# A change to a kernel

A Trainium2 kernel in raw Bass. Each change is traced through the code before it is run; then its result is given, and at the end why.

## The inputs

The reference program's inputs, by name, type and shape:

~~~text
x: float32 [3072, 128]
adj: float32 [3072, 3072]
L0_gnn_w_h: float32 [384, 128]
L0_gnn_w_hf: float32 [256, 128]
L0_gnn_wq: float32 [2, 128, 128]
L0_gnn_wk: float32 [2, 128, 128]
L0_gnn_wv: float32 [2, 128, 128]
L0_gnn_ffn_w: float32 [2, 128, 128]
L0_gnn_ffn_b: float32 [2, 128]
L1_gnn_W0: float32 [3, 128, 128]
L1_gnn_b0: float32 [128]
L1_gnn_W1: float32 [3, 128, 128]
L1_gnn_b1: float32 [128]
~~~

## The kernel

This version passes the check below. Parts that the changes do not touch are left out, as marked.

~~~python
from contextlib import ExitStack
import concourse.bass as bass
from concourse import mybir
P = 128
F32 = mybir.dt.float32
F32R = mybir.dt.float32r
BF16 = mybir.dt.bfloat16
U32 = mybir.dt.uint32
ALU = mybir.AluOpType
ACT = mybir.ActivationFunctionType
AX_X = mybir.AxisListType.X
N = 3072
TW = 512
TILES = N // TW
BLOCKS = N // P
BPT = TW // P
CH = 2
CW = CH * TW
CHUNKS = BLOCKS // CH
RAWS = 6
SPLITS = 4
HEADS = 2
DH = P // HEADS
LAYERS = 2
SLOTS = 3
BANKS = 8
TOP = 3
GATHERS = 10
POOL_MIXES = 18
CREDIT = 1
KB = 1024
def tile(t, shift=0):
    return bass.ds((t + shift) * TW, TW)
def cols(ap, n=P):
    return ap.rearrange("p (j k) -> p j k", k=n)
def gnn_kernel(nc, x_rows_d, x_cols_d, adj_t, w_h, w_hf, wq, wk, wv, ffn_w, ffn_b, cheb_w, cheb_b, out):
    with ExitStack() as ctx:
        def sb(name, width, dt=F32):
            return ctx.enter_context(nc.sbuf_tensor(name, [P, width], dt))
        def sem(name):
            return ctx.enter_context(nc.semaphore(name))
        def sems(name, n):
            return [sem(f"{name}{i}") for i in range(n)]
        ps = ctx.enter_context(nc.psum_tensor("ps", [P, BANKS * TW], F32))
        def bank(k):
            return ps[:, k * TW:(k + 1) * TW]
        plane_x = sb("plane_x", N)
        plane_y = sb("plane_y", N + TW)
        wh_s = sb("wh_s", 3 * P)
        whf_s = sb("whf_s", 2 * P)
        wq_s = sb("wq_s", LAYERS * P)
        wk_s = sb("wk_s", LAYERS * P)
        wv_s = sb("wv_s", LAYERS * P)
# ... lines 54 to 61 left out
        sum_stage = sb("sum_stage", TW)
        y_stage = sb("y_stage", TW)
        relu_stage = sb("relu_stage", TW)
        exp_stage = sb("exp_stage", TW)
        turn_stage = sb("turn_stage", TW)
# ... lines 67 to 70 left out
        squares = sb("squares", BLOCKS)
        inv_norm = sb("inv_norm", BLOCKS)
# ... lines 73 to 81 left out
        def at(name, kb, width, dt=F32):
            return nc.alloc_sbuf_tensor_at(name, [P, width], dt, offset=base + kb * KB)
        k_split = [[at(f"k_split{b}{h}", 36 * b + 12 * h, N, F32R) for h in range(HEADS)] for b in range(LAYERS)]
        v_rows = [at(f"v_rows{b}", 36 * b + 24, N) for b in range(LAYERS)]
# ... lines 86 to 94 left out
        y_rows = at("y_rows", 0, N)
        unit_hi, unit_lo = at("unit_hi", 12, N, F32R), at("unit_lo", 24, N, F32R)
# ... lines 97 to 107 left out
        y_dram = nc.dram_tensor("y_scratch", [N, P], F32)
# ... lines 109 to 117 left out
        agg_kept, gate_ready, gate_relu, gated = sem("agg_kept"), sem("gate_ready"), sem("gate_relu"), sem("gated")
        h2_ready, y0_kept, y0_cols = sem("h2_ready"), sem("y0_kept"), sem("y0_cols")
        kv_ready, k0_hi, k0_lo, v0_kept = sem("kv_ready"), sem("k0_hi"), sem("k0_lo"), sem("v0_kept")
        scores_ready, tanh_done, probs_used = sem("scores_ready"), sem("tanh_done"), sem("probs_used")
        att_kept = sem("att_kept")
        side_ready, side_done = sem("side_ready"), sem("side_done")
        relu_kept, k_hi_kept, q_hi_kept = sem("relu_kept"), sem("k_hi_kept"), sem("q_hi_kept")
        y_squared = sem("y_squared")
        y_out, x_again = sem("y_out"), sem("x_again")
        sum_eps, fl_kept = sem("sum_eps"), sem("fl_kept")
        unit_staged, unit_turned = sem("unit_staged"), sem("unit_turned")
        unit_hi_kept, unit_lo_kept = sem("unit_hi_kept"), sem("unit_lo_kept")
        block_staged, cos_ready, cos_kept = sem("block_staged"), sem("cos_ready"), sem("cos_kept")
        exp_done, top_done, index_done = sem("exp_done"), sem("top_done"), sem("index_done")
        gathered = sems("gathered", BLOCKS)
# ... lines 133 to 148 left out
            x1_turned: CREDIT, x1_cols: CREDIT, a_turned: CREDIT, a_cols_kept: CREDIT, a_lo_kept: CREDIT,
            h_staged: CREDIT, h_turned: CREDIT, h_lo_kept: CREDIT, out_free: CREDIT,
        }
        def job_f(b, tau):
            return 2 + 4 * tau if b == 0 else 27 + 3 * tau
        first_q = [0, 22]
        last_f0 = 23
        block = ctx.enter_context(nc.Block())
        def chunk_no(n_pass, t, c):
            return CHUNKS * TILES * n_pass + c + t * CHUNKS
        def split_no(n_pass, t, c):
            whole = n_pass > 1 or (n_pass == 1 and not (isinstance(t, int) and t == 0))
            return chunk_no(n_pass, t, c) - (CHUNKS if whole else 0)
        def tile_done(n_pass, tau):
            return SPLITS + CHUNKS * (TILES * n_pass + 1) + tau * CHUNKS
        def is_kept(n_pass, c):
            return n_pass > 0 and c == CHUNKS - 1
        def raw_chunk(n_pass, t, c):
            if is_kept(n_pass, c):
                return adj_kept[:, bass.ds(t * CW, CW)]
            return (raws_front if n_pass == 0 else raws_cheb)[c % RAWS][:, :]
        def loads_before(n_pass, c):
            last = CHUNKS - 1 - c % RAWS == CHUNKS - RAWS
            per_tile = CHUNKS // RAWS
            if n_pass == 0 or not last:
                return per_tile * TILES * n_pass + c // RAWS, per_tile
            return per_tile * TILES + (per_tile - 1) * TILES * (n_pass - 1), per_tile - 1
        def wait_chunk(engine, n_pass, t, c):
            before, per_tile = loads_before(n_pass, c)
            if not is_kept(n_pass, c):
                engine.wait_ge(adj_in[c % RAWS], 16 * (before + 1) + t * (16 * per_tile))
            elif n_pass == 1:
                engine.wait_ge(kept_in, 16 + t * 16)
        @block.sync
        def _(sp):
            def load(n_pass, t, c):
                if n_pass == 1 and isinstance(t, int) and RAWS <= t * CHUNKS + c < RAWS + CHUNKS:
                    sp.wait_ge(chunk_used, SPLITS + chunk_no(n_pass, t, c) - RAWS + 1)
                else:
                    sp.wait_ge(lo_kept, split_no(n_pass, t, c) + 1)
                sp.dma_start(raw_chunk(n_pass, t, c), adj_t[:, bass.ds(t * (BLOCKS * TW) + c * CW, CW)]).then_inc(
                    kept_in if is_kept(n_pass, c) else adj_in[c % RAWS], 16)
            sp.dma_start(wh_s[:, :], w_h).then_inc(loaded_first, 16)
            for t in range(TILES):
                sp.dma_start(plane_x[:, t * TW:(t + 1) * TW], x_cols_d[:, t * TW:(t + 1) * TW]).then_inc(x_in[t], 16)
            sp.dma_start(xh[:, :, 0:P], cols(x_rows_d)).then_inc(rows_in, 16)
            for n_pass in range(1 + 2 * LAYERS):
                if n_pass == 1:
                    sp.wait_ge(y_out, 16)
                    sp.wait_ge(unit_staged, TILES)
                if n_pass == 1:
                    for c in range(2 * CHUNKS):
                        if c == CHUNKS - 1:
                            sp.wait_ge(index_done, 2 + BLOCKS)
                            sp.wait_ge(exp_done, 2 + BLOCKS)
                        load(n_pass, c // CHUNKS, c % CHUNKS)
                with sp.Fori(2 if n_pass == 1 else 0, TILES) as t:
# ... lines 206 to 209 left out
        def _(pool):
# ... lines 211 to 215 left out
            pool.affine_select(out=ident[:, :], in_=ident[:, :], compare_op=ALU.not_equal, fill=1.0, base=0,
                               pattern=[[-1, P]], channel_multiplier=1).then_inc(ident_set, 1)
            pool.memset(plane_y[:, N:N + TW], 0.0).then_inc(consts_set, 1)
            def inv_root(dst, src, width):
                return pool.tensor_tensor(out=dst, in0=src, in1=half_power[:, 0:1].to_broadcast([P, width]),
                                          op=ALU.pow)
            pool.wait_ge(consts_set, 2)
            pool.wait_ge(uc_summed, BLOCKS // 2)
            inv_root(inv_norm[:, :], squares[:, :], BLOCKS).then_inc(norm_kept, 1)
            pool.wait_ge(side_done, job_f(1, TILES - 1) + 2)
            pool.dma_start(y_dram[:, :].rearrange("(j p) d -> p j d", p=P), cols(y_rows[:, :])).then_inc(y_out, 16)
            pool.wait_ge(sum_eps, 1)
            inv_root(inv_norm[:, :], squares[:, :], BLOCKS).then_inc(fl_kept, 1)
            mixes = 0
            pool.wait_ge(y_out, 16)
            for j in range(BLOCKS + 8):
                q = (j - 11) // BPT
                if (j - 11) % BPT == 0 and 0 <= q < TILES:
                    pool.wait_ge(ln_var, q + 1)
                    inv_root(inv_std[:, :], var_eps[:, :], BPT).then_inc(ln_power, 1)
                if j < BLOCKS:
                    pool.wait_ge(index_done, 2 + j + 1)
# ... lines 238 to 273 left out
        def _(act):
# ... lines 275 to 277 left out
            def copy(dst, src):
                return act.activation(dst, src, ACT.Copy)
# ... lines 280 to 294 left out
            def gate_relu_of(tau):
                act.wait_ge(gate_ready, 2 * tau + CREDIT + 1)
                act.wait_ge(y0_kept, CREDIT + tau)
                act.activation(relu_stage[:, :], ps[:, tile(tau)], ACT.Relu).then_inc(gate_relu, 1)
            def y0_of(tau):
                act.wait_ge(y0_kept, CREDIT + tau + 1)
                copy(plane_y[:, tile(tau)], y_stage[:, :]).then_inc(y0_cols, 1)
            def kv0_of(tau):
                act.wait_ge(kv_ready, 2 * tau + CREDIT + 1)
                for h in range(HEADS):
                    copy(k_split[0][h][0:DH, tile(tau)], bank(7)[h * DH:(h + 1) * DH, :]).then_inc(k0_hi, 1)
                act.wait_ge(kv_ready, 2 * tau + CREDIT + 2)
                copy(v_rows[0][:, tile(tau)], ps[:, tile(tau)]).then_inc(v0_kept, 1)
# ... lines 308 to 319 left out
                        y0_of(t - 1)
                    if c == 11:
                        kv0_of(t - 1)
            gate_relu_of(TILES - 1)
            y0_of(TILES - 1)
            kv0_of(TILES - 1)
            def relu_of(b, tau, job):
                act.wait_ge(side_ready, job + 1)
                act.activation(relu_stage[:, :], bank(7), ACT.Relu, bias=ffnb_s[:, b:b + 1]).then_inc(relu_kept, 1)
            def k_hi_of(tau, job):
                act.wait_ge(side_ready, job + 1)
                for h in range(HEADS):
                    copy(k_split[1][h][0:DH, tile(tau)], bank(7)[h * DH:(h + 1) * DH, :]).then_inc(k_hi_kept, 1)
            def q_hi_of(t, job):
                act.wait_ge(side_ready, job + 1)
                for h in range(HEADS):
                    for z in range(2):
                        copy(q_hi[h][z * DH:(z + 1) * DH, tile(t)],
                             bank(7)[h * DH:(h + 1) * DH, :]).then_inc(q_hi_kept, 1)
            def tanh_tile(b, t, after):
                for g in range(BLOCKS):
                    s = g % SLOTS
                    act.wait_ge(scores_ready, BLOCKS * (TILES * b + t) + g + 1)
                    act.wait_ge(probs_used, BLOCKS * (TILES * b + t) + g + 1)
                    act.activation(probs[s], ps[:, HEADS * s * TW:HEADS * (s + 1) * TW], ACT.Tanh).then_inc(
                        tanh_done, 1)
                    after(g)
            for b in range(LAYERS):
                q_hi_of(0, first_q[b])
                def first(g):
                    if b and g == 5:
                        relu_of(0, TILES - 1, last_f0)
                    if b and g == 9:
                        k_hi_of(TILES - 1, last_f0 + 1)
                    if g == 18:
                        q_hi_of(1, 1 if b == 0 else last_f0 + 3)
                tanh_tile(b, 0, first)
                with act.Fori(1, TILES) as t:
                    def later(g):
                        f = job_f(b, t - 1)
                        if g == 5:
                            relu_of(b, t - 1, f)
                        if b == 0 and g == 9:
                            k_hi_of(t - 1, f + 1)
                        if g == 18:
                            q_hi_of(t + 1, f + (3 if b == 0 else 2))
                    tanh_tile(b, t, later)
                if b == 0:
                    act.dma_start(plane_x[:, :], x_rows_d).then_inc(x_again, 16)
            relu_of(1, TILES - 1, job_f(1, TILES - 1))
            for t in range(TILES):
                act.wait_ge(unit_turned, t + 1)
                copy(unit_hi[:, t * TW:(t + 1) * TW], bank(t)).then_inc(unit_hi_kept, 1)
            def stage_block(j, i):
                for z, unit in enumerate((unit_hi, unit_lo)):
                    ins = copy(block_split[i][:, z * P:(z + 1) * P], unit[:, bass.ds(j * P, P)].bitcast(F32))
                ins.then_inc(block_staged, 1)
            def cos_block(q, i, last=False):
                for n in range(TILES):
                    u = TILES * i + n
# ... lines 380 to 390 left out
            def top_exp(q):
                act.wait_ge(top_done, BPT * q + BPT)
                act.activation(cols(weight_e[:, :], TOP)[:, bass.ds(BPT * q, BPT), :],
                               cols(top_v[:, :], 8)[:, bass.ds(BPT * q, BPT), 0:TOP], ACT.Exp).then_inc(weight_exp, 1)
            def diff_exp(q):
                act.wait_ge(weight_diff, q + 1)
                w = weight_e[:, bass.ds(q * (BPT * TOP), BPT * TOP)]
                act.activation(w, w, ACT.Exp).then_inc(weight_exp, 1)
            def cos_tile(q, last=False):
                for i in range(BPT):
                    cos_block(q, i, last)
                    if i == 0:
                        top_exp(q - 1)
                    if i == 1:
                        diff_exp(q - 1)
            act.wait_ge(unit_lo_kept, 1)
            stage_block(0, 0)
            stage_block(1, 1)
            for i in range(BPT):
# ... lines 410 to 415 left out
            def a_stage_of(b, tau):
                act.wait_ge(chunk_used, tile_done(1 + 2 * b, tau))
                act.wait_ge(a_turned, CREDIT + TILES * b + tau)
                act.wait_ge(a_cols_kept, CREDIT + TILES * b + tau)
                copy(sum_stage[:, :], ps[:, tile(tau)]).then_inc(a_staged, 1)
            def a_hi_of(b, tau):
                act.wait_ge(a_turned, CREDIT + TILES * b + tau + 1)
                copy(a_hi[:, tile(tau)], bank(6)).then_inc(a_hi_kept, 1)
            def pos_of(b, tau):
                act.wait_ge(chunk_used, tile_done(2 + 2 * b, tau))
                act.wait_ge(h_staged, CREDIT + TILES * b + tau)
                act.activation(relu_stage[:, :], ps[:, tile(tau)], ACT.Relu, bias=chebb_s[:, b:b + 1]).then_inc(pos_kept, 1)
            def exp_of(b, tau):
                act.wait_ge(neg_kept, TILES * b + tau + 1)
                act.activation(exp_stage[:, :], exp_stage[:, :], ACT.Exp).then_inc(exp_kept, 1)
            def h_hi_of(tau):
                act.wait_ge(h_turned, CREDIT + tau + 1)
                copy(z_hi[:, tile(tau)], bank(6)).then_inc(h_hi_kept, 1)
# ... lines 434 to 466 left out
        def _(pe):
            def adj_chunk(n_pass, t, c, zh, zl, his, los):
                pe.wait_ge(lo_kept, RAWS + split_no(n_pass, t, c) + 1)
                hi, lo = his[c % SPLITS], los[c % SPLITS]
                for i in range(CH):
                    j = c * CH + i
                    zj = slice(j * P, (j + 1) * P)
                    part = slice(i * TW, (i + 1) * TW)
                    dst = ps[:, tile(t)]
                    pe.matmul(dst, zh[:, zj], hi[:, part], start=(j == 0), stop=False)
                    pe.matmul(dst, zh[:, zj], lo[:, part], start=False, stop=False)
                    mm = pe.matmul(dst, zl[:, zj], hi[:, part], start=False, stop=(j == BLOCKS - 1))
                mm.then_inc(chunk_used, 1)
# ... lines 480 to 486 left out
            def turn(dst, src):
                for q in range(BPT):
                    mm = pe.transpose(dst[:, q * P:(q + 1) * P], src[:, q * P:(q + 1) * P], ident[:, :])
                return mm
# ... lines 491 to 513 left out
            def gate_of(tau):
                pe.wait_ge(agg_kept, tau + 1)
                pe.matmul(ps[:, tile(tau)], wh_s[:, P:2 * P], plane_x[:, tile(tau)], start=True, stop=False)
                pe.matmul(ps[:, tile(tau)], whf_s[:, 0:P], sum_stage[:, :], start=False, stop=True).then_inc(
                    gate_ready, 1)
                pe.wait_ge(k0_lo, 2 * tau + CREDIT)
                pe.matmul(bank(7), whf_s[:, P:2 * P], sum_stage[:, :], start=True, stop=True).then_inc(gate_ready, 1)
            def h2_of(tau):
                pe.wait_ge(gate_relu, tau + 1)
                pe.matmul(ps[:, tile(tau)], wh_s[:, 2 * P:3 * P], plane_x[:, tile(tau)], start=True,
                          stop=True).then_inc(h2_ready, 1)
            def kv0_of(tau):
                pe.wait_ge(y0_kept, CREDIT + tau + 1)
                pe.matmul(bank(7), wk_s[:, 0:P], y_stage[:, :], start=True, stop=True).then_inc(kv_ready, 1)
                for q in range(BPT):
                    mm = pe.matmul(ps[:, bass.ds(tau * TW + q * P, P)], y_stage[:, q * P:(q + 1) * P], wv_s[:, 0:P],
                                   start=True, stop=True)
                mm.then_inc(kv_ready, 1)
# ... lines 532 to 550 left out
                    if c == 9:
                        kv0_of(t - 1)
                    adj_chunk(0, t, c, *front)
            gate_of(TILES - 1)
            h2_of(TILES - 1)
            kv0_of(TILES - 1)
            def score(b, t, g):
                pe.wait_ge(tanh_done, BLOCKS * (TILES * b + t) + g + 1)
                for h in range(HEADS):
                    dst = bank(HEADS * (g % SLOTS) + h)
                    kb = k_split[b][h][:, g * P:(g + 1) * P]
                    pe.matmul(dst, kb, q_hi[h][:, tile(t)], start=True, stop=False)
                    mm = pe.matmul(dst, kb, q_lo[h][:, tile(t)], start=False, stop=True)
                mm.then_inc(scores_ready, 1)
            def weigh(b, t, g):
                pe.wait_ge(tanh_done, SLOTS + BLOCKS * (TILES * b + t) + g + 1)
                for h in range(HEADS):
                    mm = pe.matmul(bank(6)[h * DH:(h + 1) * DH, :],
                                   v_rows[b][:, g * P + h * DH:g * P + (h + 1) * DH],
                                   probs[g % SLOTS][:, h * TW:(h + 1) * TW],
                                   start=(g == 0), stop=(g == BLOCKS - 1))
                mm.then_inc(probs_used, 1)
            def feed(b, tau, job):
                pe.wait_ge(att_kept, CREDIT + TILES * b + tau + 1)
                pe.wait_ge(side_done, job)
                pe.matmul(bank(7), ffn_s[:, b * P:(b + 1) * P], sum_stage[:, :], start=True, stop=True).then_inc(
                    side_ready, 1)
            def keys(job):
                pe.wait_ge(side_done, job)
                pe.matmul(bank(7), wk_s[:, P:2 * P], y_stage[:, :], start=True, stop=True).then_inc(side_ready, 1)
            def values(job):
                pe.wait_ge(side_done, job)
                for q in range(BPT):
                    mm = pe.matmul(bank(7)[:, q * P:(q + 1) * P], y_stage[:, q * P:(q + 1) * P], wv_s[:, P:2 * P],
                                   start=True, stop=True)
                mm.then_inc(side_ready, 1)
            def queries(b, t, job):
                if not (isinstance(job, int) and job == 0):
                    pe.wait_ge(side_done, job)
                pe.matmul(bank(7), wq_s[:, b * P:(b + 1) * P], plane_y[:, tile(t)], start=True, stop=True).then_inc(
                    side_ready, 1)
            def y_to_rows(job):
                pe.wait_ge(side_done, job)
                turn(bank(7), y_stage).then_inc(side_ready, 1)
            pe.wait_ge(k0_lo, 2 * TILES + CREDIT)
            pe.wait_ge(v0_kept, TILES)
            pe.wait_ge(y0_cols, CREDIT + TILES)
            for b in range(LAYERS):
                queries(b, 0, first_q[b])
                pe.wait_ge(side_done, first_q[b] + 1)
                score(b, 0, 0)
                score(b, 0, 1)
                for g in range(BLOCKS):
                    if b and g == 2:
                        feed(0, TILES - 1, last_f0)
                    if b and g == 6:
                        keys(last_f0 + 1)
                    if b and g == 10:
                        values(last_f0 + 2)
                    if g == 15:
                        queries(b, 1, 1 if b == 0 else last_f0 + 3)
                    if g + 2 < BLOCKS:
                        if b and g + 2 == BLOCKS - BPT:
                            pe.wait_ge(side_done, last_f0 + 3)
                        score(b, 0, g + 2)
                    if g == 0:
                        pe.wait_ge(att_kept, CREDIT + TILES * b)
                    weigh(b, 0, g)
                with pe.Fori(1, TILES) as t:
                    f = job_f(b, t - 1)
                    pe.wait_ge(side_done, f)
                    score(b, t, 0)
                    score(b, t, 1)
                    for g in range(BLOCKS):
                        if g == 2:
                            feed(b, t - 1, f)
                        if g == 6 and b == 0:
                            keys(f + 1)
                        if g == 6 and b == 1:
                            y_to_rows(f + 1)
                        if g == 10 and b == 0:
                            values(f + 2)
                        if g == 15:
                            queries(b, t + 1, f + (3 if b == 0 else 2))
                        if g + 2 < BLOCKS:
                            score(b, t, g + 2)
                        if g == 0:
                            pe.wait_ge(att_kept, CREDIT + TILES * b + t)
                        weigh(b, t, g)
            feed(1, TILES - 1, job_f(1, TILES - 1))
            y_to_rows(job_f(1, TILES - 1) + 1)
            pe.wait_ge(tanh_done, SLOTS + LAYERS * TILES * BLOCKS)
            for t in range(TILES):
                pe.wait_ge(unit_staged, t + 1)
                turn(bank(t), (relu_stage, exp_stage)[t % 2]).then_inc(unit_turned, 1)
            pe.wait_ge(unit_lo_kept, TILES)
            with pe.Fori(0, TILES) as q:
                for i in range(BPT):
                    pe.wait_ge(block_staged, BPT * q + i + 1)
# ... lines 650 to 675 left out
            def turn_h(b, tau):
                pe.wait_ge(h_staged, CREDIT + TILES * b + tau + 1)
                pe.wait_ge(h_lo_kept, CREDIT + TILES * b + tau)
                turn(bank(6), turn_stage).then_inc(h_turned, 1)
# ... lines 680 to 715 left out
        def _(dve):
            def copy(dst, src):
                return dve.tensor_scalar(dst, src, 1.0, None, ALU.mult)
            def sub(dst, a, b):
                return dve.tensor_tensor(out=dst, in0=a, in1=b.bitcast(F32), op=ALU.subtract)
            def low_part(n_pass, t, c, his, los):
                dve.wait_ge(hi_kept, split_no(n_pass, t, c) + 1)
                sub(los[c % SPLITS][:, :], raw_chunk(n_pass, t, c), his[c % SPLITS][:, :]).then_inc(lo_kept, 1)
# ... lines 724 to 736 left out
            def agg_of(tau):
                dve.wait_ge(gate_ready, 2 * tau + CREDIT)
                dve.wait_ge(chunk_used, tile_done(0, tau))
                dve.tensor_tensor(out=sum_stage[:, :], in0=ps[:, tile(tau)], in1=plane_y[:, tile(tau)],
                                  op=ALU.add).then_inc(agg_kept, 1)
            def gate_of(tau):
                dve.wait_ge(gate_ready, 2 * tau + CREDIT + 2)
                dve.wait_ge(gate_relu, tau + 1)
                dve.tensor_tensor(out=relu_stage[:, :], in0=bank(7), in1=relu_stage[:, :], op=ALU.mult).then_inc(
                    gated, 1)
            def y0_of(tau):
                dve.wait_ge(h2_ready, tau + 1)
                dve.wait_ge(gated, tau + 1)
                dve.wait_ge(kv_ready, 2 * tau + CREDIT)
                dve.wait_ge(y0_cols, CREDIT + tau)
                dve.tensor_tensor(out=y_stage[:, :], in0=ps[:, tile(tau)], in1=relu_stage[:, :], op=ALU.add).then_inc(
                    y0_kept, 1)
            def k0_lo_of(tau):
                for h in range(HEADS):
                    dve.wait_ge(k0_hi, 2 * tau + h + 1)
                    k = k_split[0][h]
                    sub(k[DH:P, tile(tau)], bank(7)[h * DH:(h + 1) * DH, :], k[0:DH, tile(tau)]).then_inc(k0_lo, 1)
# ... lines 759 to 778 left out
                    if c == 11:
                        k0_lo_of(t - 1)
            agg_of(TILES - 1)
            gate_of(TILES - 1)
            y0_of(TILES - 1)
            k0_lo_of(TILES - 1)
            dve.wait_ge(loaded, 16 * 8)
            def att_of(b, tau):
                dve.wait_ge(probs_used, SLOTS + BLOCKS * (TILES * b + 1) + tau * BLOCKS)
                copy(sum_stage[:, :], bank(6)).then_inc(att_kept, 1)
            def y_of(b, tau):
                dve.wait_ge(relu_kept, TILES * b + tau + 1)
                dve.tensor_tensor(out=y_stage[:, :], in0=plane_y[:, tile(tau)], in1=relu_stage[:, :],
                                  op=ALU.add).then_inc(side_done, 1)
            def k_lo_of(tau):
                for h in range(HEADS):
                    dve.wait_ge(k_hi_kept, 2 * tau + h + 1)
                    k = k_split[1][h]
                    ins = sub(k[DH:P, tile(tau)], bank(7)[h * DH:(h + 1) * DH, :], k[0:DH, tile(tau)])
                ins.then_inc(side_done, 1)
            def v_of(tau, job):
                dve.wait_ge(side_ready, job + 1)
                copy(v_rows[1][:, tile(tau)], bank(7)).then_inc(side_done, 1)
            def q_lo_of(t, n):
                for h in range(HEADS):
                    dve.wait_ge(q_hi_kept, 4 * n + 2 * h + 2)
                    for z in range(2):
                        part = slice(z * DH, (z + 1) * DH)
                        ins = sub(q_lo[h][part, tile(t)], bank(7)[h * DH:(h + 1) * DH, :], q_hi[h][part, tile(t)])
                ins.then_inc(side_done, 1)
            def rows_of(tau, job):
                dve.wait_ge(side_ready, job + 1)
                copy(y_rows[:, tile(tau)], bank(7)).then_inc(side_done, 1)
                dve.wait_ge(side_done, job + 1)
                dve.tensor_tensor(out=exp_stage[:, :], in0=y_rows[:, tile(tau)], in1=y_rows[:, tile(tau)],
                                  op=ALU.mult).then_inc(y_squared, 1)
                dve.wait_ge(y_squared, 2 * tau + 1)
                dve.tensor_reduce(squares[:, bass.ds(BPT * tau, BPT)], cols(exp_stage[:, :]), AX_X,
                                  ALU.add).then_inc(y_squared, 1)
            for b in range(LAYERS):
                q_lo_of(0, 7 * b)
                if b:
                    att_of(0, TILES - 1)
                    y_of(0, TILES - 1)
                    dve.wait_ge(side_done, last_f0 + 1)
                    copy(plane_y[:, (TILES - 1) * TW:N], y_stage[:, :])
                    k_lo_of(TILES - 1)
                    v_of(TILES - 1, last_f0 + 2)
                q_lo_of(1, 7 * b + 1)
                with dve.Fori(1, TILES) as t:
                    f = job_f(b, t - 1)
                    att_of(b, t - 1)
                    y_of(b, t - 1)
                    if b == 0:
                        dve.wait_ge(side_done, f + 1)
                        copy(plane_y[:, tile(t, -1)], y_stage[:, :])
                        k_lo_of(t - 1)
                        v_of(t - 1, f + 2)
                    else:
                        rows_of(t - 1, f + 1)
                    q_lo_of(t + 1, 7 * b + t + 1)
            f = job_f(1, TILES - 1)
            att_of(1, TILES - 1)
            y_of(1, TILES - 1)
            rows_of(TILES - 1, f + 1)
            for b in range(LAYERS):
                w0, w2 = (cheb_s[:, (3 * b + k) * P:(3 * b + k + 1) * P] for k in (0, 2))
                dve.tensor_tensor(out=cheb_mix[:, 2 * b * P:(2 * b + 1) * P], in0=w0, in1=w2, op=ALU.subtract)
                ins = dve.tensor_scalar(cheb_mix[:, (2 * b + 1) * P:(2 * b + 2) * P], w2, 2.0, None, ALU.mult)
            ins.then_inc(weights_mixed, 1)
            dve.wait_ge(y_squared, 2 * TILES)
            dve.tensor_scalar(squares[:, :], squares[:, :], P * 1e-6, None, ALU.add).then_inc(sum_eps, 1)
            dve.wait_ge(fl_kept, 1)
            def unit_lo_of(t):
                dve.wait_ge(unit_hi_kept, t + 1)
                nodes = slice(t * TW, (t + 1) * TW)
                sub(unit_lo[:, nodes], bank(t), unit_hi[:, nodes]).then_inc(unit_lo_kept, 1)
            for t in range(TILES):
                if t >= 2:
                    dve.wait_ge(unit_turned, t - 1)
                scale = inv_norm[:, BPT * t:BPT * (t + 1)].unsqueeze(2).to_broadcast([P, BPT, P])
                dve.tensor_tensor(out=cols((relu_stage, exp_stage)[t % 2][:, :]), in0=cols(y_rows[:, t * TW:(t + 1) * TW]),
                                  in1=scale, op=ALU.mult).then_inc(unit_staged, 1)
                if t:
                    unit_lo_of(t - 1)
            unit_lo_of(TILES - 1)
            def per_block(ap, q, n):
                return ap[:, BPT * q:BPT * (q + 1)].unsqueeze(2).to_broadcast([P, BPT, n])
            def of_tile(ap, q):
                return cols(ap[:, :], TOP)[:, BPT * q:BPT * (q + 1), :]
# ... lines 869 to 905 left out
            def normal(dst, src, i):
                return dve.tensor_scalar(dst[:, i * P:(i + 1) * P], src[:, i * P:(i + 1) * P],
                                         mean_var[:, 2 * i:2 * i + 1], inv_std[:, i:i + 1], ALU.subtract, ALU.mult)
            def find_top(j):
                dve.wait_ge(cos_kept, BANKS + TILES * (j + 1))
                top = top_v[:, j * 8:(j + 1) * 8]
                dve.max(top, cos_rows[j % 2][:, :]).then_inc(top_done, 1)
                dve.wait_ge(top_done, j + 1)
                dve.max_index(top_i[:, j * 8:(j + 1) * 8], top, cos_rows[j % 2][:, :]).then_inc(index_done, 1)
# ... lines 915 to 938 left out
                def due(lag):
                    return (j - lag) % BPT == 0 and 0 <= (j - lag) // BPT < TILES
# ... lines 941 to 960 left out
            def a_cols_of(b, tau):
                dve.wait_ge(a_staged, TILES * b + tau + 1)
                copy(a_cols[:, tile(tau)], sum_stage[:, :]).then_inc(a_cols_kept, 1)
            def a_lo_of(b, tau):
                dve.wait_ge(a_hi_kept, TILES * b + tau + 1)
                sub(a_lo[:, tile(tau)], bank(6), a_hi[:, tile(tau)]).then_inc(a_lo_kept, 1)
            def neg_of(b, tau):
                dve.wait_ge(pos_kept, TILES * b + tau + 1)
                dve.tensor_scalar(exp_stage[:, :], ps[:, tile(tau)], chebb_s[:, b:b + 1], 0.0, ALU.add, ALU.min).then_inc(
                    neg_kept, 1)
# ... lines 971 to 978 left out
            def h_lo_of(tau):
                dve.wait_ge(h_hi_kept, tau + 1)
                sub(z_lo[:, tile(tau)], bank(6), z_hi[:, tile(tau)]).then_inc(h_lo_kept, 1)
# ... lines 982 to 987 left out
            def result(tau):
                dve.wait_ge(ln_power, TILES + 1 + tau)
                dve.wait_ge(out_free, CREDIT + tau)
                for i in range(BPT):
                    ins = normal(out_stage, sum_stage, i)
                ins.then_inc(row_out, 1)
# ... lines 994 to 1025 left out
def kernel(x, adj, L0_gnn_w_h, L0_gnn_w_hf, L0_gnn_wq, L0_gnn_wk, L0_gnn_wv, L0_gnn_ffn_w, L0_gnn_ffn_b,
# ... lines 1027 to 1030 left out
    def rows(a):
        a = np.asarray(a)
        return a.reshape(-1, P, a.shape[-1]).transpose(1, 0, 2).reshape(P, -1)
    def side(w):
        return np.asarray(w).transpose(2, 0, 1).reshape(P, -1)
# ... lines 1036 to 1053 left out
    args = [nc.dram_tensor(f"in_{k}", v.shape, F32, kind="ExternalInput").ap() for k, v in arrays.items()]
    out = nc.dram_tensor("out_rows", (P, N), F32, kind="ExternalOutput").ap()
# ... lines 1056 to 1060 left out
~~~

## The check

Each version is built for the chip and then run in the instruction-level simulator with its race detector on. The run must end, and the outputs must be finite and agree with the reference within bounds. A version can fail by a data race, a semaphore race, a deadlock, NaN or inf, wrong values, a read of memory that it has not written, or a refusal by the build. The simulator fills memory that was never written with NaN and refuses most reads of bytes that still belong to an earlier tile.

## Change 1, to the kernel above

~~~diff
--- before.py
+++ after.py
@@ -124,9 +124,7 @@
         relu_kept, k_hi_kept, q_hi_kept = sem("relu_kept"), sem("k_hi_kept"), sem("q_hi_kept")
         y_squared = sem("y_squared")
         y_out, x_again = sem("y_out"), sem("x_again")
-        sum_eps, fl_kept = sem("sum_eps"), sem("fl_kept")
-        unit_staged, unit_turned = sem("unit_staged"), sem("unit_turned")
-        unit_hi_kept, unit_lo_kept = sem("unit_hi_kept"), sem("unit_lo_kept")
+        fl_kept, unit_staged, unit_hi_kept = sem("fl_kept"), sem("unit_staged"), sem("unit_hi_kept")
         block_staged, cos_ready, cos_kept = sem("block_staged"), sem("cos_ready"), sem("cos_kept")
         exp_done, top_done, index_done = sem("exp_done"), sem("top_done"), sem("index_done")
         gathered = sems("gathered", BLOCKS)
@@ -149,10 +147,10 @@
             x1_turned: CREDIT, x1_cols: CREDIT, a_turned: CREDIT, a_cols_kept: CREDIT, a_lo_kept: CREDIT,
             h_staged: CREDIT, h_turned: CREDIT, h_lo_kept: CREDIT, out_free: CREDIT,
         }
+        first_q, last_tile, second_q = [0, 27], [1, 28], [6, 31]
         def job_f(b, tau):
-            return 2 + 4 * tau if b == 0 else 27 + 3 * tau
-        first_q = [0, 22]
-        last_f0 = 23
+            return [7, 32][b] + 4 * tau
+        last_side = job_f(1, TILES)
         block = ctx.enter_context(nc.Block())
         def chunk_no(n_pass, t, c):
             return CHUNKS * TILES * n_pass + c + t * CHUNKS
@@ -194,7 +192,11 @@
             sp.dma_start(xh[:, :, 0:P], cols(x_rows_d)).then_inc(rows_in, 16)
             for n_pass in range(1 + 2 * LAYERS):
                 if n_pass == 1:
-                    sp.wait_ge(y_out, 16)
+                    with sp.Fori(0, TILES) as t:
+                        sp.wait_ge(side_done, job_f(1, 0) + 2 + t * 4)
+                        sp.dma_start(y_dram[:, :].rearrange("(j p) d -> p j d", p=P)[:, bass.ds(t * BPT, BPT), :],
+                                     cols(y_rows[:, tile(t)])).then_inc(y_out, 16)
+                    sp.wait_ge(y_out, 16 * TILES)
                     sp.wait_ge(unit_staged, TILES)
                 if n_pass == 1:
                     for c in range(2 * CHUNKS):
@@ -222,12 +224,12 @@
             pool.wait_ge(consts_set, 2)
             pool.wait_ge(uc_summed, BLOCKS // 2)
             inv_root(inv_norm[:, :], squares[:, :], BLOCKS).then_inc(norm_kept, 1)
-            pool.wait_ge(side_done, job_f(1, TILES - 1) + 2)
-            pool.dma_start(y_dram[:, :].rearrange("(j p) d -> p j d", p=P), cols(y_rows[:, :])).then_inc(y_out, 16)
-            pool.wait_ge(sum_eps, 1)
-            inv_root(inv_norm[:, :], squares[:, :], BLOCKS).then_inc(fl_kept, 1)
+            with pool.Fori(0, TILES) as t:
+                pool.wait_ge(y_squared, 3 + 3 * t)
+                rows = bass.ds(t * BPT, BPT)
+                inv_root(inv_norm[:, rows], squares[:, rows], BPT).then_inc(fl_kept, 1)
             mixes = 0
-            pool.wait_ge(y_out, 16)
+            pool.wait_ge(y_out, 16 * TILES)
             for j in range(BLOCKS + 8):
                 q = (j - 11) // BPT
                 if (j - 11) % BPT == 0 and 0 <= q < TILES:
@@ -320,16 +322,20 @@
                         y0_of(t - 1)
                     if c == 11:
                         kv0_of(t - 1)
-            gate_relu_of(TILES - 1)
-            y0_of(TILES - 1)
-            kv0_of(TILES - 1)
             def relu_of(b, tau, job):
                 act.wait_ge(side_ready, job + 1)
                 act.activation(relu_stage[:, :], bank(7), ACT.Relu, bias=ffnb_s[:, b:b + 1]).then_inc(relu_kept, 1)
-            def k_hi_of(tau, job):
+            def last_gate_of(job):
+                act.wait_ge(side_ready, job + 1)
+                act.wait_ge(y0_kept, CREDIT + TILES - 1)
+                act.activation(relu_stage[:, :], bank(7), ACT.Relu).then_inc(side_done, 1)
+            def unit_hi_of(tau, job):
+                act.wait_ge(side_ready, job + 1)
+                copy(unit_hi[:, tile(tau)], bank(7)).then_inc(unit_hi_kept, 1)
+            def k_hi_of(b, tau, job):
                 act.wait_ge(side_ready, job + 1)
                 for h in range(HEADS):
-                    copy(k_split[1][h][0:DH, tile(tau)], bank(7)[h * DH:(h + 1) * DH, :]).then_inc(k_hi_kept, 1)
+                    copy(k_split[b][h][0:DH, tile(tau)], bank(7)[h * DH:(h + 1) * DH, :]).then_inc(k_hi_kept, 1)
             def q_hi_of(t, job):
                 act.wait_ge(side_ready, job + 1)
                 for h in range(HEADS):
@@ -347,12 +353,17 @@
             for b in range(LAYERS):
                 q_hi_of(0, first_q[b])
                 def first(g):
-                    if b and g == 5:
-                        relu_of(0, TILES - 1, last_f0)
-                    if b and g == 9:
-                        k_hi_of(TILES - 1, last_f0 + 1)
-                    if g == 18:
-                        q_hi_of(1, 1 if b == 0 else last_f0 + 3)
+                    f = last_tile[b]
+                    if b == 0 and g == 4:
+                        last_gate_of(f)
+                    if b == 0 and g == 13:
+                        k_hi_of(0, TILES - 1, f + 3)
+                    if b == 1 and g == 5:
+                        relu_of(0, TILES - 1, f)
+                    if b == 1 and g == 9:
+                        k_hi_of(1, TILES - 1, f + 1)
+                    if g == 19:
+                        q_hi_of(1, second_q[b])
                 tanh_tile(b, 0, first)
                 with act.Fori(1, TILES) as t:
                     def later(g):
@@ -360,16 +371,16 @@
                         if g == 5:
                             relu_of(b, t - 1, f)
                         if b == 0 and g == 9:
-                            k_hi_of(t - 1, f + 1)
-                        if g == 18:
-                            q_hi_of(t + 1, f + (3 if b == 0 else 2))
+                            k_hi_of(1, t - 1, f + 1)
+                        if b == 1 and g == 14:
+                            unit_hi_of(t - 1, f + 2)
+                        if g == 19:
+                            q_hi_of(t + 1, f + 3)
                     tanh_tile(b, t, later)
                 if b == 0:
                     act.dma_start(plane_x[:, :], x_rows_d).then_inc(x_again, 16)
             relu_of(1, TILES - 1, job_f(1, TILES - 1))
-            for t in range(TILES):
-                act.wait_ge(unit_turned, t + 1)
-                copy(unit_hi[:, t * TW:(t + 1) * TW], bank(t)).then_inc(unit_hi_kept, 1)
+            unit_hi_of(TILES - 1, job_f(1, TILES - 1) + 2)
             def stage_block(j, i):
                 for z, unit in enumerate((unit_hi, unit_lo)):
                     ins = copy(block_split[i][:, z * P:(z + 1) * P], unit[:, bass.ds(j * P, P)].bitcast(F32))
@@ -403,7 +414,7 @@
                         top_exp(q - 1)
                     if i == 1:
                         diff_exp(q - 1)
-            act.wait_ge(unit_lo_kept, 1)
+            act.wait_ge(side_done, last_side)
             stage_block(0, 0)
             stage_block(1, 1)
             for i in range(BPT):
@@ -551,9 +562,6 @@
                     if c == 9:
                         kv0_of(t - 1)
                     adj_chunk(0, t, c, *front)
-            gate_of(TILES - 1)
-            h2_of(TILES - 1)
-            kv0_of(TILES - 1)
             def score(b, t, g):
                 pe.wait_ge(tanh_done, BLOCKS * (TILES * b + t) + g + 1)
                 for h in range(HEADS):
@@ -575,13 +583,24 @@
                 pe.wait_ge(side_done, job)
                 pe.matmul(bank(7), ffn_s[:, b * P:(b + 1) * P], sum_stage[:, :], start=True, stop=True).then_inc(
                     side_ready, 1)
-            def keys(job):
+            def last_gate(job):
                 pe.wait_ge(side_done, job)
-                pe.matmul(bank(7), wk_s[:, P:2 * P], y_stage[:, :], start=True, stop=True).then_inc(side_ready, 1)
-            def values(job):
+                pe.matmul(bank(7), wh_s[:, P:2 * P], plane_x[:, N - TW:N], start=True, stop=False)
+                pe.matmul(bank(7), whf_s[:, 0:P], sum_stage[:, :], start=False, stop=True).then_inc(side_ready, 1)
+            def last_f1(job):
+                pe.wait_ge(side_done, job)
+                pe.matmul(bank(7), whf_s[:, P:2 * P], sum_stage[:, :], start=True, stop=True).then_inc(side_ready, 1)
+            def last_h2(job):
+                pe.wait_ge(side_done, job)
+                pe.matmul(bank(7), wh_s[:, 2 * P:3 * P], plane_x[:, N - TW:N], start=True, stop=True).then_inc(
+                    side_ready, 1)
+            def keys(b, job):
+                pe.wait_ge(side_done, job)
+                pe.matmul(bank(7), wk_s[:, b * P:(b + 1) * P], y_stage[:, :], start=True, stop=True).then_inc(side_ready, 1)
+            def values(b, job):
                 pe.wait_ge(side_done, job)
                 for q in range(BPT):
-                    mm = pe.matmul(bank(7)[:, q * P:(q + 1) * P], y_stage[:, q * P:(q + 1) * P], wv_s[:, P:2 * P],
+                    mm = pe.matmul(bank(7)[:, q * P:(q + 1) * P], y_stage[:, q * P:(q + 1) * P], wv_s[:, b * P:(b + 1) * P],
                                    start=True, stop=True)
                 mm.then_inc(side_ready, 1)
             def queries(b, t, job):
@@ -592,26 +611,44 @@
             def y_to_rows(job):
                 pe.wait_ge(side_done, job)
                 turn(bank(7), y_stage).then_inc(side_ready, 1)
-            pe.wait_ge(k0_lo, 2 * TILES + CREDIT)
-            pe.wait_ge(v0_kept, TILES)
-            pe.wait_ge(y0_cols, CREDIT + TILES)
+            def unit_to_columns(tau, job):
+                pe.wait_ge(unit_staged, tau + 1)
+                pe.wait_ge(side_done, job)
+                turn(bank(7), turn_stage).then_inc(side_ready, 1)
+            pe.wait_ge(agg_kept, TILES)
+            pe.wait_ge(k0_lo, 2 * (TILES - 1) + CREDIT)
+            pe.wait_ge(v0_kept, TILES - 1)
+            pe.wait_ge(y0_cols, CREDIT + TILES - 1)
             for b in range(LAYERS):
                 queries(b, 0, first_q[b])
                 pe.wait_ge(side_done, first_q[b] + 1)
                 score(b, 0, 0)
                 score(b, 0, 1)
                 for g in range(BLOCKS):
-                    if b and g == 2:
-                        feed(0, TILES - 1, last_f0)
-                    if b and g == 6:
-                        keys(last_f0 + 1)
-                    if b and g == 10:
-                        values(last_f0 + 2)
-                    if g == 15:
-                        queries(b, 1, 1 if b == 0 else last_f0 + 3)
+                    f = last_tile[b]
+                    if b == 0:
+                        if g == 1:
+                            last_gate(f)
+                        if g == 4:
+                            last_f1(f + 1)
+                        if g == 7:
+                            last_h2(f + 2)
+                        if g == 10:
+                            keys(0, f + 3)
+                        if g == 13:
+                            values(0, f + 4)
+                    else:
+                        if g == 2:
+                            feed(0, TILES - 1, f)
+                        if g == 6:
+                            keys(1, f + 1)
+                        if g == 10:
+                            values(1, f + 2)
+                    if g == 16:
+                        queries(b, 1, second_q[b])
                     if g + 2 < BLOCKS:
-                        if b and g + 2 == BLOCKS - BPT:
-                            pe.wait_ge(side_done, last_f0 + 3)
+                        if g + 2 == BLOCKS - BPT:
+                            pe.wait_ge(side_done, second_q[b])
                         score(b, 0, g + 2)
                     if g == 0:
                         pe.wait_ge(att_kept, CREDIT + TILES * b)
@@ -625,25 +662,25 @@
                         if g == 2:
                             feed(b, t - 1, f)
                         if g == 6 and b == 0:
-                            keys(f + 1)
+                            keys(1, f + 1)
                         if g == 6 and b == 1:
                             y_to_rows(f + 1)
                         if g == 10 and b == 0:
-                            values(f + 2)
-                        if g == 15:
-                            queries(b, t + 1, f + (3 if b == 0 else 2))
+                            values(1, f + 2)
+                        if g == 11 and b == 1:
+                            unit_to_columns(t - 1, f + 2)
+                        if g == 16:
+                            queries(b, t + 1, f + 3)
                         if g + 2 < BLOCKS:
                             score(b, t, g + 2)
                         if g == 0:
                             pe.wait_ge(att_kept, CREDIT + TILES * b + t)
                         weigh(b, t, g)
-            feed(1, TILES - 1, job_f(1, TILES - 1))
-            y_to_rows(job_f(1, TILES - 1) + 1)
-            pe.wait_ge(tanh_done, SLOTS + LAYERS * TILES * BLOCKS)
-            for t in range(TILES):
-                pe.wait_ge(unit_staged, t + 1)
-                turn(bank(t), (relu_stage, exp_stage)[t % 2]).then_inc(unit_turned, 1)
-            pe.wait_ge(unit_lo_kept, TILES)
+            f = job_f(1, TILES - 1)
+            feed(1, TILES - 1, f)
+            y_to_rows(f + 1)
+            unit_to_columns(TILES - 1, f + 2)
+            pe.wait_ge(side_done, last_side)
             with pe.Fori(0, TILES) as q:
                 for i in range(BPT):
                     pe.wait_ge(block_staged, BPT * q + i + 1)
@@ -779,9 +816,6 @@
                     if c == 11:
                         k0_lo_of(t - 1)
             agg_of(TILES - 1)
-            gate_of(TILES - 1)
-            y0_of(TILES - 1)
-            k0_lo_of(TILES - 1)
             dve.wait_ge(loaded, 16 * 8)
             def att_of(b, tau):
                 dve.wait_ge(probs_used, SLOTS + BLOCKS * (TILES * b + 1) + tau * BLOCKS)
@@ -790,15 +824,15 @@
                 dve.wait_ge(relu_kept, TILES * b + tau + 1)
                 dve.tensor_tensor(out=y_stage[:, :], in0=plane_y[:, tile(tau)], in1=relu_stage[:, :],
                                   op=ALU.add).then_inc(side_done, 1)
-            def k_lo_of(tau):
+            def k_lo_of(b, tau, n):
                 for h in range(HEADS):
-                    dve.wait_ge(k_hi_kept, 2 * tau + h + 1)
-                    k = k_split[1][h]
+                    dve.wait_ge(k_hi_kept, 2 * n + h + 1)
+                    k = k_split[b][h]
                     ins = sub(k[DH:P, tile(tau)], bank(7)[h * DH:(h + 1) * DH, :], k[0:DH, tile(tau)])
                 ins.then_inc(side_done, 1)
-            def v_of(tau, job):
+            def v_of(b, tau, job):
                 dve.wait_ge(side_ready, job + 1)
-                copy(v_rows[1][:, tile(tau)], bank(7)).then_inc(side_done, 1)
+                copy(v_rows[b][:, tile(tau)], bank(7)).then_inc(side_done, 1)
             def q_lo_of(t, n):
                 for h in range(HEADS):
                     dve.wait_ge(q_hi_kept, 4 * n + 2 * h + 2)
@@ -812,56 +846,67 @@
                 dve.wait_ge(side_done, job + 1)
                 dve.tensor_tensor(out=exp_stage[:, :], in0=y_rows[:, tile(tau)], in1=y_rows[:, tile(tau)],
                                   op=ALU.mult).then_inc(y_squared, 1)
-                dve.wait_ge(y_squared, 2 * tau + 1)
-                dve.tensor_reduce(squares[:, bass.ds(BPT * tau, BPT)], cols(exp_stage[:, :]), AX_X,
-                                  ALU.add).then_inc(y_squared, 1)
+                dve.wait_ge(y_squared, 3 * tau + 1)
+                sums = squares[:, bass.ds(BPT * tau, BPT)]
+                dve.tensor_reduce(sums, cols(exp_stage[:, :]), AX_X, ALU.add).then_inc(y_squared, 1)
+                dve.wait_ge(y_squared, 3 * tau + 2)
+                dve.tensor_scalar(sums, sums, P * 1e-6, None, ALU.add).then_inc(y_squared, 1)
+            def unit_of(tau, job):
+                dve.wait_ge(fl_kept, tau + 1)
+                scale = inv_norm[:, bass.ds(BPT * tau, BPT)].unsqueeze(2).to_broadcast([P, BPT, P])
+                dve.tensor_tensor(out=cols(turn_stage[:, :]), in0=cols(y_rows[:, tile(tau)]), in1=scale,
+                                  op=ALU.mult).then_inc(unit_staged, 1)
+                dve.wait_ge(unit_hi_kept, tau + 1)
+                sub(unit_lo[:, tile(tau)], bank(7), unit_hi[:, tile(tau)]).then_inc(side_done, 1)
+            def y_to_columns(tau, job):
+                dve.wait_ge(side_done, job + 1)
+                copy(plane_y[:, tile(tau)], y_stage[:, :])
             for b in range(LAYERS):
                 q_lo_of(0, 7 * b)
-                if b:
+                f = last_tile[b]
+                if b == 0:
+                    dve.wait_ge(side_ready, f + 2)
+                    dve.wait_ge(side_done, f + 1)
+                    dve.tensor_tensor(out=relu_stage[:, :], in0=bank(7), in1=relu_stage[:, :], op=ALU.mult).then_inc(
+                        side_done, 1)
+                    dve.wait_ge(side_ready, f + 3)
+                    dve.wait_ge(side_done, f + 2)
+                    dve.wait_ge(kv_ready, 2 * (TILES - 1) + CREDIT)
+                    dve.wait_ge(y0_cols, CREDIT + TILES - 1)
+                    dve.tensor_tensor(out=y_stage[:, :], in0=bank(7), in1=relu_stage[:, :], op=ALU.add).then_inc(
+                        side_done, 1)
+                    y_to_columns(TILES - 1, f + 2)
+                    k_lo_of(0, TILES - 1, 0)
+                    v_of(0, TILES - 1, f + 4)
+                else:
                     att_of(0, TILES - 1)
                     y_of(0, TILES - 1)
-                    dve.wait_ge(side_done, last_f0 + 1)
-                    copy(plane_y[:, (TILES - 1) * TW:N], y_stage[:, :])
-                    k_lo_of(TILES - 1)
-                    v_of(TILES - 1, last_f0 + 2)
+                    y_to_columns(TILES - 1, f)
+                    k_lo_of(1, TILES - 1, TILES)
+                    v_of(1, TILES - 1, f + 2)
                 q_lo_of(1, 7 * b + 1)
                 with dve.Fori(1, TILES) as t:
                     f = job_f(b, t - 1)
                     att_of(b, t - 1)
                     y_of(b, t - 1)
                     if b == 0:
-                        dve.wait_ge(side_done, f + 1)
-                        copy(plane_y[:, tile(t, -1)], y_stage[:, :])
-                        k_lo_of(t - 1)
-                        v_of(t - 1, f + 2)
+                        y_to_columns(t - 1, f)
+                        k_lo_of(1, t - 1, t)
+                        v_of(1, t - 1, f + 2)
                     else:
                         rows_of(t - 1, f + 1)
+                        unit_of(t - 1, f + 2)
                     q_lo_of(t + 1, 7 * b + t + 1)
             f = job_f(1, TILES - 1)
             att_of(1, TILES - 1)
             y_of(1, TILES - 1)
             rows_of(TILES - 1, f + 1)
+            unit_of(TILES - 1, f + 2)
             for b in range(LAYERS):
                 w0, w2 = (cheb_s[:, (3 * b + k) * P:(3 * b + k + 1) * P] for k in (0, 2))
                 dve.tensor_tensor(out=cheb_mix[:, 2 * b * P:(2 * b + 1) * P], in0=w0, in1=w2, op=ALU.subtract)
                 ins = dve.tensor_scalar(cheb_mix[:, (2 * b + 1) * P:(2 * b + 2) * P], w2, 2.0, None, ALU.mult)
             ins.then_inc(weights_mixed, 1)
-            dve.wait_ge(y_squared, 2 * TILES)
-            dve.tensor_scalar(squares[:, :], squares[:, :], P * 1e-6, None, ALU.add).then_inc(sum_eps, 1)
-            dve.wait_ge(fl_kept, 1)
-            def unit_lo_of(t):
-                dve.wait_ge(unit_hi_kept, t + 1)
-                nodes = slice(t * TW, (t + 1) * TW)
-                sub(unit_lo[:, nodes], bank(t), unit_hi[:, nodes]).then_inc(unit_lo_kept, 1)
-            for t in range(TILES):
-                if t >= 2:
-                    dve.wait_ge(unit_turned, t - 1)
-                scale = inv_norm[:, BPT * t:BPT * (t + 1)].unsqueeze(2).to_broadcast([P, BPT, P])
-                dve.tensor_tensor(out=cols((relu_stage, exp_stage)[t % 2][:, :]), in0=cols(y_rows[:, t * TW:(t + 1) * TW]),
-                                  in1=scale, op=ALU.mult).then_inc(unit_staged, 1)
-                if t:
-                    unit_lo_of(t - 1)
-            unit_lo_of(TILES - 1)
             def per_block(ap, q, n):
                 return ap[:, BPT * q:BPT * (q + 1)].unsqueeze(2).to_broadcast([P, BPT, n])
             def of_tile(ap, q):
~~~

### Trace

1. Hunks in order.
- Semaphores `sum_eps`, `unit_turned` and `unit_lo_kept` go; `fl_kept`, `unit_staged` and `unit_hi_kept` stay.
- Job table: `first_q=[0,27]`, `last_tile=[1,28]`, `second_q=[6,31]`, `job_f=[7,32][b]+4*tau`, `last_side=job_f(1,TILES)`.
- sync: six stores of `y_rows` tiles to `y_dram`, each +16 on `y_out`.
- pool: six inverse roots on `squares`/`inv_norm`, paced by `y_squared`; it waits for `y_out` at 96.
- act: front drain removed; `last_gate_of`, `unit_hi_of` and `k_hi_of(b,..)` added; query copies at g=19; `stage_block` gated by `side_done >= last_side`.
- pe: the last front tile's gate, f1, h2, keys and values become jobs on bank 7; `unit_to_columns` is a job; final wait on `last_side`.
- dve: matching consumers, `unit_of` through `turn_stage`, `squares` epsilon per tile, old unit loop removed.

2. Job numbers, layer 0. PE issues queries 0, then `last_gate(1)`, `last_f1(2)`, `last_h2(3)`, `keys(0,4)`, `values(0,5)`, queries 6. The loop at t=1 has f=7: feed 7, keys 8, values 9, queries 10. At t=3, f=15 gives 15 to 18. At t=5, f=23 gives 23 to 26. The next job is 27, which equals `first_q[1]`.

3. Job numbers, layer 1. Queries 27, feed 28, keys 29, values 30, queries 31 (`second_q[1]`). The loop at t=1 has f=32: feed 32, rows 33, unit 34, queries 35. At t=5, f=48 gives 48 to 51. After the loop f=52: feed 52, `y_to_rows(53)`, `unit_to_columns(5, 54)`. No query follows, so the jobs are 0 to 54.

4. Is every job closed by exactly one `side_done`? Job 0: `q_lo_of`, value 1. Job 1: ACT's Relu, 2. Job 2: the DVE multiply, 3. Job 3: the add, 4. Then `k_lo_of` 5, `v_of` 6, `q_lo_of` 7. Five loop trips of y, k, v, q add 20, giving 27. Layer 1 adds q, y, k, v, q: 32. Five trips of y, rows, unit, q add 20: 52. The tail adds `y_of` 53, `rows_of` 54, `unit_of` 55. In `rows_of` the square, sum and epsilon increment `y_squared`, not `side_done`. The printed total is 55.

5. ACT increments job 1 while DVE owns the rest. Can the two race? ACT waits `side_ready >= 2`, and PE issued that job after `side_done >= 1`. DVE waits `side_done >= f+1 = 2` before its multiply. The increments are serial.

6. Does the layer 0 interleave progress? PE's `last_f1` at g=4 needs ACT's job 1, placed after tanh 4; score 4 was issued at PE g=2. PE's `values` at g=13 needs `k_hi_of` after tanh 13; score 13 was issued at g=11, and tanh 13 needs weigh 10. Queries 6 at g=16 feed ACT at g=19, and score 19 is issued at g=17. Nothing cycles here.

7. Are the last keys and values written before use? Blocks 20 to 23 belong to tile 5. At g+2=20 PE waits `side_done >= second_q[0] = 6`, so jobs 0 to 5 are closed, `v_of` included. Weigh 20 comes later on the same path. In layer 1 the wait is 31, after values 30.

8. Bank 5 was the front aggregate of tile 5. `agg_of` reads it, and PE waits `agg_kept >= TILES` before scoring. Bank 4 was read by ACT for tile 4's values; `v0_kept >= 5` covers that. Bank 7's earlier reader is covered by `k0_lo >= 2*5+1`.

9. Staging. `relu_stage` is rewritten by `last_gate_of` after `y0_kept >= 6`, the credit plus tiles 0 to 4. The add into `y_stage` waits `kv_ready >= 11` and `y0_cols >= 6`. `sum_stage` is next overwritten by `att_of(0,0)`, which DVE issues after job 5 and `q_lo_of(1,7)`; PE's readers are long closed.

10. `k_hi_kept` counts: b=0 tail n=0 waits 1 and 2; loop t=1 waits 3 and 4; t=5 waits 11 and 12; b=1 n=6 waits 13 and 14. ACT issues twelve before that last pair, in the same order.

11. The unit path. `y_squared` gains 3 per tile: Pool waits 3, 6, ..., 18 and gives `fl_kept` 1 to 6. `unit_of` then writes `turn_stage`, and PE waits both `unit_staged` and `side_done >= f+2`. ACT copies to `unit_hi`, then DVE subtracts after `unit_hi_kept`. The next `turn_stage` write follows that, so the transpose has finished reading.

12. Do `y_rows`, `unit_hi` and `unit_lo` at 0, 12 and 24 KiB hit live data? They cover `k_split[0][0]`, `k_split[0][1]` and `v_rows[0]`. Their layer 0 readers ended before `att_of(0,5)` passed its `probs_used` wait. Layer 1's arrays start at 36 KiB. No live overlap is visible.

13. sync waits 34+4t: row job 33 closes at 34, row job 53 at 54. It stores from SBUF to DRAM, which is legal. The Trainium skill's "DMA: Bandwidth & Descriptors" warns that DMAs in flight sharing a semaphore mix their partial increments; the waits here ask for all 96, so partial values decide nothing. All six waits are reachable.

14. `last_side` evaluates to 32+4*6 = 56. ACT executes `act.wait_ge(side_done, last_side)` before `stage_block(0, 0)`, and PE executes `pe.wait_ge(side_done, last_side)` before its cosine loop. Step 4 ends at 55. The tail tile has three jobs, while the formula counts four.

15. Could a credit supply the missing one? Part of the credit table is left out. With one credit, the passing code's `pe.wait_ge(side_done, first_q[b] + 1)`, which is 1 for b=0, would open before `q_lo_of(0, 0)` and score unwritten `q_lo`. The explicit `CREDIT +` on credited waits is also absent from every `side_done` wait. So it starts at 0.

16. Could another engine increment later? DVE's printed `find_top` waits on `cos_kept`, which needs PE's cosine products and ACT's copies, both behind the wait. Pool needs `index_done`; sync stalls at c=11 on `index_done`. `cos_block`, `near_terms`, `mix_rows` and others are left out, and no printed line shows a `side_done` increment among them.

17. Forecast. The new data accesses traced close, and the removed front drain is replaced by jobs. The certain fault on every schedule is the wait for 56 on a semaphore that reaches 55: ACT and PE halt there, and the rest wait on them. A deadlock is expected.

Verdict before the run: it deadlocks (chance of passing: 4 in 100).

### Result

The version deadlocked.

~~~text
DeadlockException: Deadlock detected!
simulate(): machine quiescent with 20 timeline(s) still parked — deadlock:
  core 0 I-1987: parked on SemWait { wait: SyncWait { sync_type: semaphore, id: 150, ant_name: Some("side_done"), wait_mode: sem_ge_imm, wait_value: Some(56), wait_reg: None }, receive_overhead_ns: 8 }
  core 0 I-258: parked on SemWait { wait: SyncWait { sync_type: semaphore, id: 120, ant_name: Some("chunk_used"), wait_mode: sem_ge_imm, wait_value: Some(77), wait_reg: None }, receive_overhead_ns: 0 }
  core 0 I-4412: parked on SemWait { wait: SyncWait { sync_type: semaphore, id: 150, ant_name: Some("side_done"), wait_mode: sem_ge_imm, wait_value: Some(56), wait_reg: None }, receive_overhead_ns: 12 }
  core 0 I-5964: parked on SemWait { wait: SyncWait { sync_type: semaphore, id: 162, ant_name: Some("cos_kept"), wait_mode: sem_ge_imm, wait_value: Some(14), wait_reg: None }, receive_overhead_ns: 7 }
[cut]
~~~

## Trying a fix

Step 14 found this fault: I-1987 and I-4412 are parked on `side_done` >= 56, the value of `last_side` in the waits it quotes. The message is cut. A repair can supply the real last total, 55, and the shared definition mends both waits.

~~~diff
--- before.py
+++ after.py
@@ -151,5 +151,5 @@
         def job_f(b, tau):
             return [7, 32][b] + 4 * tau
-        last_side = job_f(1, TILES)
+        last_side = job_f(1, TILES) - 1
         block = ctx.enter_context(nc.Block())
         def chunk_no(n_pass, t, c):
~~~

`last_side` becomes 55, which the last `unit_of` supplies after its subtraction from bank 7 into `unit_lo`, so both waits open and neither opens before that data is written. The cosine phase now runs for the first time with this change. A race there, on a buffer handled in left-out lines, could have been hidden, but the printed lifetimes and counts trace clean, so a pass is likely. Chance of passing: 88 in 100.

The patched version passed the check.

The run confirms that 55 opens both final waits and that the left-out consumers pass with this change; the patched version was not run on a chip. The patch cures the fault, since 55 is the count after the last `unit_lo` write. It adds no surplus order and gives up no part of the change. The two waits on `last_side` could each be lowered instead.

## Why change 1 failed

The deciding rule, that a threshold above the total of increments never opens, follows from the code's arithmetic. The Trainium skill's "Debugging Trainium Hangs" lists unsatisfiable semaphore waits as a cause of hangs, so a chip would hang too; not run. Before the change these waits had a semaphore of their own, `unit_lo_kept`: one increment per tile, with ACT waiting for 1 and PE for `TILES`, so no job formula entered.

The trace in hindsight. Step 14 decided it, on the count from step 4.

Step 9 is false: "`att_of(0,0)`, which DVE issues after job 5 and `q_lo_of(1,7)`"; for b = 0 the call `q_lo_of(1, 7 * b + 1)` is `q_lo_of(1, 1)`. The ordering claimed still holds.

Step 16 is false: "sync stalls at c=11 on `index_done`"; sync stops earlier, at c = 6, on the `chunk_used` wait of `load`.

Steps 15 and 16 leaned on the partly hidden credit table and left-out helpers. The parked waits settle that neither supplied the missing increment. The pass of the patched version settles that the rest of the change meets the check in the simulator.

To carry over. When a closing wait reuses a per-trip job formula one trip past the end, count the jobs of the peeled last trip separately and compare the threshold with the total of increments.
